# A change to a kernel

A Trainium2 kernel in Tile for eight cores. Each change is traced through the code before it is run; then its result is given, and at the end why.

## The inputs

From the reference program:

~~~python
kernel_name = 'mk_macaron_d1_jaxref_r8_c31123'
_drawn_inputs = setup_float32
def setup_float32(seed: int=0):
    np.random.seed(seed)
    _w = jnp.asarray
    def _L0_attn_setup():
        import jax, jax.numpy as jnp
        import numpy as np
        HIDDEN = 128
        HEADS = 16
        HEAD_DIM = HIDDEN // HEADS
        key = jax.random.key(0)
        ks = jax.random.split(key, 9)
        s = 1.0 / np.sqrt(HIDDEN)
        def lin(kw, kb):
            W = jax.random.uniform(kw, (HIDDEN, HIDDEN), jnp.float32, -s, s)
            b = jax.random.uniform(kb, (HIDDEN,), jnp.float32, -s, s)
            return (W, b)
        Wq, bq = lin(ks[0], ks[1])
        Wk, bk = lin(ks[2], ks[3])
        Wv, bv = lin(ks[4], ks[5])
        Wo, bo = lin(ks[6], ks[7])
        x = jax.random.normal(ks[8], (2, 256, HIDDEN), jnp.float32)
        return {'x': x, 'Wq': Wq, 'bq': bq, 'Wk': Wk, 'bk': bk, 'Wv': Wv, 'bv': bv, 'Wo': Wo, 'bo': bo}
    _L0_attn_in = _L0_attn_setup()
    def _L0_ffn_setup():
        import jax, jax.numpy as jnp
        import numpy as np
        K = 2
        key = jax.random.key(0)
        ks = jax.random.split(key, 7)
        B, S, D, E = (2, 256, 128, 8)
        H = 4 * D
        sd = 1.0 / np.sqrt(D)
        sh = 1.0 / np.sqrt(H)
        return {'x': jax.random.normal(ks[0], (B, S, D), jnp.float32), 'Wr': jax.random.normal(ks[1], (D, E), jnp.float32) * sd, 'br': jax.random.normal(ks[2], (E,), jnp.float32) * sd, 'W1': jax.random.normal(ks[3], (E, D, H), jnp.float32) * sd, 'b1': jax.random.normal(ks[4], (E, H), jnp.float32) * sd, 'W2': jax.random.normal(ks[5], (E, H, D), jnp.float32) * sh, 'b2': jax.random.normal(ks[6], (E, D), jnp.float32) * sh}
    _L0_ffn_in = _L0_ffn_setup()
    _d = {'L0_attn_x': _L0_attn_in['x'], 'L0_attn_Wq': _L0_attn_in['Wq'], 'L0_attn_bq': _L0_attn_in['bq'], 'L0_attn_Wk': _L0_attn_in['Wk'], 'L0_attn_bk': _L0_attn_in['bk'], 'L0_attn_Wv': _L0_attn_in['Wv'], 'L0_attn_bv': _L0_attn_in['bv'], 'L0_attn_Wo': _L0_attn_in['Wo'], 'L0_attn_bo': _L0_attn_in['bo'], 'L0_ffn_Wr': _L0_ffn_in['Wr'], 'L0_ffn_br': _L0_ffn_in['br'], 'L0_ffn_W1': _L0_ffn_in['W1'], 'L0_ffn_b1': _L0_ffn_in['b1'], 'L0_ffn_W2': _L0_ffn_in['W2'], 'L0_ffn_b2': _L0_ffn_in['b2']}
    _x0 = _d['L0_attn_x']
    _d['L0_attn_x'] = jax.random.normal(jax.random.fold_in(jax.random.key(0), 1), (8, 512, 128), dtype=_x0.dtype)
    del _x0
    return _d
def setup_float32(seed=0):
    import zlib
    import numpy as np
    out = dict(_drawn_inputs(seed))
    spreads = {}
    factors = {'L0_attn_Wq': 2.751, 'L0_attn_bq': 8.0, 'L0_attn_Wk': 2.67, 'L0_attn_bk': 8.0}
    for name, (base, spread) in spreads.items():
        noise = np.random.default_rng([zlib.crc32(name.encode()), seed]).standard_normal(out[name].shape)
        drawn = base * np.exp(spread * noise) if base else spread * noise
        out[name] = jnp.asarray(drawn.astype(out[name].dtype))
    for name, factor in factors.items():
        out[name] = (out[name] * factor).astype(out[name].dtype)
    return out
def setup_inputs():
    return {k: jnp.asarray(v).astype(jnp.bfloat16) for k, v in setup_float32(0).items()}
~~~

## The kernel

This version passes the check below.

~~~python
import contextlib
import numpy as np
from concourse import mybir, bass
F32 = mybir.dt.float32
BF = mybir.dt.bfloat16
I32 = mybir.dt.int32
ACTF = mybir.ActivationFunctionType
OP = mybir.AluOpType
AX = mybir.AxisListType
ET = mybir.EngineType
P = 128
E = 8
S = 512
SCALE = float(1.0 / np.sqrt(8))
BOUND = 60.0
def input_shard_spec():
    return {"L0_attn_x": (("core_a", "core_b", "hbm"), None, None)}
def run(first, *others):
    while True:
        for _ in range(first[1]):
            try:
                next(first[0])
            except StopIteration:
                return
        for gen, n in others:
            for _ in range(n):
                next(gen, None)
def kernel(tc, ins, outs):
    nc = tc.nc
    out = outs[0]
    g = lambda n: ins["L0_" + n]
    with (
        tc.sbuf_pool(name="const", bufs=1) as cp,
        tc.sbuf_pool(name="big", bufs=1) as bp,
        tc.sbuf_pool(name="work", bufs=2) as wp,
        contextlib.ExitStack() as stack,
    ):
        stack.enter_context(tc.block(schedule_with_timeline_sim=True))
        nc.scalar.preload_act_table_set("natural_log_exp_and_others")
        BANKS = {"up": 3, "S": 3, "ph": 2, "ch": 1, "acc": 1, "po": 1, "acc3": 1, "acc4": 1, "up4": 2}
        phases = []
        def ps(tag, shape, dt=F32, name=None):
            pool = phases[-1]["outer" if "outer" in phases[-1] and tag in ("ph", "ch", "acc") else "pool"]
            return pool.tile(list(shape), dt, name=name or tag, tag=tag, bufs=BANKS[tag])
        xs = bp.tile([P, 4, P], BF, name="xs")
        nc.sync.dma_start(out=xs[:], in_=g("attn_x")[0].rearrange("(p c) d -> p c d", c=4))
        ident = cp.tile([P, P], BF, name="ident")
        identf = cp.tile([P, P], F32, name="identf")
        warm = cp.tile([P, 512], BF, name="warm")
        b2p = cp.tile([P, P], BF, name="b2p")
        brow = cp.tile([P, P], BF, name="brow")
        onesb = cp.tile([P, P], BF, name="onesb")
        eps = cp.tile([P, 1], F32, name="eps")
        nc.vector.memset(ident[:], 1.0)
        nc.vector.memset(warm[:], 0.0)
        nc.vector.memset(eps[:], 1e-5)
        nc.vector.memset(b2p[:], 0.0)
        nc.vector.memset(brow[:], 0.0)
        nc.vector.memset(onesb[:], 1.0)
        wr = cp.tile([P, E], BF, name="wr")
        brb = cp.tile([P, E], BF, name="brb")
        w1 = bp.tile([P, E, 512], BF, name="w1")
        w2 = bp.tile([P, E, 4, P], BF, name="w2")
        w1v = g("ffn_W1").rearrange("e d h -> d e h")
        w2v = g("ffn_W2").rearrange("e (p c) d -> p e c d", c=4)
        w1b = bp.tile([P, E, 512], BF, name="w1b")
        nc.scalar.dma_start(out=w1b[0:1], in_=warm[0:1].unsqueeze(1).to_broadcast([1, E, 512]))
        nc.scalar.dma_start(out=w1[0:1], in_=g("ffn_b1")[:, :].rearrange("(o e) h -> o e h", o=1))
        nc.scalar.dma_start(out=wr[:], in_=g("ffn_Wr")[:, :])
        nc.scalar.dma_start(out=brb[:], in_=g("ffn_br")[:].partition_broadcast(P))
        nc.scalar.dma_start(out=b2p[0:8], in_=g("ffn_b2")[:, :])
        for i in range(4):
            es = slice(2 * i, 2 * i + 2)
            nc.sync.dma_start(out=w1[1:P, es], in_=w1v[1:P, es])
            nc.sync.dma_start(out=w1b[1:P, es], in_=w1v[0:1, es].to_broadcast([P - 1, 2, 512]))
            nc.sync.dma_start(out=w2[:, es], in_=w2v[:, es])
        wqkvo = bp.tile([P, 4, P], BF, name="wqkvo")
        bvb = cp.tile([P, P], BF, name="bvb")
        bob = cp.tile([P, P], BF, name="bob")
        for i, n in enumerate(["Wq", "Wk", "Wv", "Wo"]):
            nc.sync.dma_start(out=wqkvo[:, i], in_=g("attn_" + n)[:, :])
        nc.sync.dma_start(out=brow[0:1], in_=g("attn_bq")[:].rearrange("(o p) -> o p", o=1))
        nc.sync.dma_start(out=brow[1:2], in_=g("attn_bk")[:].rearrange("(o p) -> o p", o=1))
        nc.sync.dma_start(out=bvb[:], in_=g("attn_bv")[:].partition_broadcast(P))
        nc.sync.dma_start(out=bob[:], in_=g("attn_bo")[:].partition_broadcast(P))
        sel = cp.tile([P, E, P], BF, name="sel")
        vaug = bp.tile([P, 4, 16, 9], BF, name="vaug")
        oslow = bp.tile([P, 4, P], BF, name="oslow")
        x1 = bp.tile([P, 4, P], F32, name="x1")
        x1b = bp.tile([P, 4, P], F32, name="x1b")
        x2 = bp.tile([P, 4, P], F32, name="x2")
        kT = bp.tile([P, S], BF, name="kT")
        qc = bp.tile([P, S], BF, name="qc")
        qm = bp.tile([P, 16, S], BF, name="qm")
        fin = bp.tile([P, 4, P], BF, name="fin")
        wrc = cp.tile([P, E], F32, name="wrc")
        bT = cp.tile([P, 2], F32, name="bT")
        wT = bp.tile([P, 4, P], BF, name="wT")
        w1c = bp.tile([P, E, 512], BF, name="w1c")
        mx = cp.tile([P, 4], F32, name="mx")
        flag = cp.tile([P, 1], I32, name="flag")
        is0 = cp.tile([P, 1], F32, name="is0")
        not0 = cp.tile([P, 1], F32, name="not0")
        nc.vector.memset(is0[:], 0.0)
        nc.vector.memset(is0[0:1], 1.0)
        nc.vector.memset(not0[:], 1.0)
        nc.vector.memset(not0[0:1], 0.0)
        def prep_w1(e, eng):
            eng.tensor_tensor(w1c[:, e], w1[:, e], w1b[:, e], OP.subtract)
        def ln_stats(src, n):
            st = wp.tile([P, n, 6], F32, name=f"st{n}")
            mv = wp.tile([P, n, 2], F32, name=f"mv{n}")
            for c in range(n):
                nc.vector.bn_stats(st[:, c], src[:, c])
            for c in range(n):
                nc.vector.bn_aggr(mv[:, c], st[:, c])
            lv = wp.tile([P, n], F32, name=f"lv{n}")
            nc.scalar.activation(lv[:], mv[:, :, 1], ACTF.Ln, bias=eps[:])
            rs = wp.tile([P, n], F32, name=f"rs{n}")
            nc.scalar.activation(rs[:], lv[:], ACTF.Exp, scale=-0.5)
            return rs, mv
        def normalized(src, n, rs, mv):
            xn = wp.tile([P, n, P], BF, name=f"xn{n}")
            for c in range(n):
                nc.vector.tensor_scalar(xn[:, c], src[:, c], mv[:, c, 0:1], rs[:, c:c + 1], OP.subtract, OP.mult)
            return xn
        def transposed(xn, n, pivot, name):
            pt = ps("ch", (P, n * P), BF, "pt")
            for c in range(n):
                nc.tensor.transpose(pt[:, c * P:(c + 1) * P], xn[:, c], ident[:])
            xT = wp.tile([P, n * P], BF, name=name + str(n))
            if pivot:
                nc.vector.tensor_scalar(xT[:], pt[:], not0[:], is0[:], OP.mult, OP.add)
            else:
                nc.vector.tensor_copy(xT[:], pt[:])
            return xT
        def router_in(src, n, f32):
            pt = ps("ch", (P, n * P), F32 if f32 else BF, "ptr")
            for c in range(n):
                nc.tensor.transpose(pt[:, c * P:(c + 1) * P], src[:, c], (identf if f32 else ident)[:])
            xT = wp.tile([P, n * P], F32, name=f"xT{n}{f32}")
            if f32:
                nc.vector.tensor_copy(xT[:], pt[:])
            else:
                nc.scalar.copy(xT[:], pt[:])
            return xT
        def router(xT, n, rs, res):
            pr = ps("ch", (P, n, E), F32, "pr")
            for c in range(n):
                nc.tensor.matmul(pr[:, c], xT[:, c * P:(c + 1) * P], wrc[:], start=True, stop=True)
            bc = [P, n, E]
            sc = wp.tile(bc, F32, name=f"sc{n}")
            m8 = wp.tile([P, n, 8], F32, name=f"m8{n}")
            ex = wp.tile(bc, F32, name=f"ex{n}")
            sm = wp.tile([P, n], F32, name=f"sm{n}")
            for c in range(n):
                nc.vector.scalar_tensor_tensor(sc[:, c], pr[:, c], rs[:, c:c + 1], brb[:], OP.mult, OP.add)
            for c in range(n):
                nc.vector.max(m8[:, c], sc[:, c])
            nc.vector.tensor_tensor(ex[:], sc[:], m8[:, :, 0:1].to_broadcast(bc), OP.subtract)
            nc.scalar.activation(ex[:], ex[:], ACTF.Exp)
            for c in range(n):
                nc.vector.scalar_tensor_tensor(ex[:, c], sc[:, c], m8[:, c, 1:2], ex[:, c], OP.is_ge, OP.mult)
            nc.vector.tensor_reduce(out=sm[:], in_=ex[:], axis=AX.X, op=OP.add)
            nc.vector.reciprocal(sm[:], sm[:])
            w = wp.tile(bc, F32, name=f"w{n}", bufs=3)
            nc.vector.scalar_tensor_tensor(w[:], ex[:], 0.5, sm[:].unsqueeze(2).to_broadcast(bc), OP.mult, OP.mult)
            res["w"] = w
            yield
        def ffn(res, n, src, dst, act, phtag="ph", accs=("acc",), off=0):
            N = n * P
            kk = 512 // N
            w1v4 = w1c[:].rearrange("p e (i k) -> p e i k", k=4)
            hts, box = {}, {"u": 0, "y": 0}
            sums = [wp.tile([P, n, P], F32, name=f"sums{n}{i}") for i in range(3 - n)]
            def up(e):
                hts[e] = hT = wp.tile([P, 4, N], BF, name=f"hT{n}", bufs=4)
                for k0 in range(0, 4, kk):
                    ph = ps(phtag, (P, kk, N), F32, "ph")
                    for k in range(kk):
                        nc.tensor.matmul(ph[:, k], w1v4[:, e, :, k0 + k], res["xo"][:, off * P:off * P + N], start=True, stop=True)
                    d = hT[:, k0:k0 + kk]
                    if box["u"] in act if isinstance(act, set) else box["u"] * act[0] % act[1] < act[0]:
                        nc.scalar.activation(d, ph[:], ACTF.Relu)
                    else:
                        nc.vector.tensor_scalar(d, ph[:], 0.0, None, OP.max)
                    box["u"] += 1
                    yield
            def down(e):
                if e % 2 == 0:
                    y = box["yt"] = ps(accs[box["y"] % len(accs)], (P, 2, n, P), F32, "y")
                    box["y"] += 1
                y = box["yt"]
                for k in range(4):
                    for c in range(n):
                        nc.tensor.matmul(y[:, e % 2, c], hts[e][:, k, c * P:(c + 1) * P], w2[:, e, k],
                                         start=(e % 2 == 0 and k == 0 and c == 0), stop=False, skip_group_check=True)
                nc.tensor.matmul(y[:, e % 2], sel[:, e], b2p[:].unsqueeze(1).to_broadcast([P, n, P]),
                                 start=False, stop=True, skip_group_check=True)
            def combine(e0):
                m, last = len(sums), e0 + 2 == E
                for e in (e0, e0 + 1):
                    for c in range(n):
                        acc = sums[0 if last else e % m][:, c]
                        y, w = box["yt"][:, e % 2, c], res["w"][:, off + c, e:e + 1]
                        if m == 2 and e == 1:
                            nc.vector.tensor_scalar(acc, y, w, None, OP.mult)
                        else:
                            nc.vector.scalar_tensor_tensor(dst[:, c] if e == E - 1 else acc, y, w,
                                                           acc if e else src[:, c], OP.mult, OP.add)
                if m == 2 and e0 + 4 == E:
                    nc.vector.tensor_tensor(sums[0][:], sums[0][:], sums[1][:], OP.add)
            for e in range(E):
                yield from up(e)
                if e:
                    down(e - 1)
                    yield
                if e and e % 2 == 0:
                    while "w" not in res:
                        yield
                    combine(e - 2)
                    yield
            down(E - 1)
            combine(E - 2)
            yield
        def weights(res):
            wgp = wp.tile([P, 2, P], BF, name="wgp")
            nc.gpsimd.memset(wgp[:], 0.0)
            while "w" not in res:
                yield
            nc.vector.tensor_copy(wgp[:, :, 0:E], res["w"][:])
            pw = ps("ch", (P, 256), BF, "pw")
            for c in range(2):
                nc.tensor.transpose(pw[:, c * P:(c + 1) * P], wgp[:, c], ident[:])
            res["wgT"] = wgT = wp.tile([P, 256], BF, name="wgT")
            nc.vector.tensor_copy(wgT[:], pw[:])
            yield
            res["wb"] = wb = wp.tile([P, E, 256], BF, name="wb")
            for e in range(0, E, 2):
                pb = ps("up", (P, 2, 256), F32, "pb")
                for i in range(2):
                    nc.tensor.matmul(pb[:, i], sel[:, e + i], wgT[:], start=True, stop=True)
                nc.vector.tensor_tensor(wb[:, e:e + 2, 0:P], pb[:, :, 0:P], res["xo"][:, 0:P].unsqueeze(1).to_broadcast([P, 2, P]),
                                        OP.mult)
                nc.scalar.copy(wb[:, e:e + 2, P:256], pb[:, :, P:256])
                yield
        def ffn_weighted(res, off, src, dst, act):
            ts = slice(off * P, (off + 1) * P)
            w1v4 = w1c[:].rearrange("p e (i k) -> p e i k", k=4)
            order, hts = range(E), {}
            acc = ps("acc", (P, P), F32, "acc")
            nc.tensor.matmul(acc[:], res["wgT"][:, ts], b2p[:], start=True, stop=False, skip_group_check=True)
            def down(e):
                for k in range(4):
                    nc.tensor.matmul(acc[:], hts[e][:, k], w2[:, e, k], start=False, stop=(k == 3 and e == order[-1]),
                                     skip_group_check=True)
            for i, e in enumerate(order):
                wt = res["wb"][:, e, ts]
                hts[e] = hT = wp.tile([P, 4, P], BF, name="hT1", bufs=4)
                ph = ps("ph", (P, 4, P), F32, "ph")
                for k in range(4):
                    nc.tensor.matmul(ph[:, k], w1v4[:, e, :, k], wt if act else res["xo"][:, ts], start=True, stop=True)
                if act:
                    nc.scalar.activation(hT[:], ph[:], ACTF.Relu)
                else:
                    nc.vector.scalar_tensor_tensor(hT[:], ph[:], 0.0, wt.unsqueeze(1).to_broadcast([P, 4, P]), OP.max, OP.mult)
                yield
                if i:
                    down(order[i - 1])
                    yield
            down(order[-1])
            nc.vector.tensor_tensor(dst[:, 0], acc[:], src[:, 0], OP.add)
            yield
        def head(src, n, f32, res):
            xT = router_in(src, n, f32)
            if not f32:
                yield
            rs, mv = ln_stats(src, n)
            if not f32:
                yield
            xn = normalized(src, n, rs, mv)
            if f32:
                yield
            res["xo"] = transposed(xn, n, True, f"xo{f32}")
            if not f32:
                yield
            yield from router(xT, n, rs, res)
        def hp(gen):
            while True:
                with tc.high_priority():
                    try:
                        next(gen)
                    except StopIteration:
                        return
                yield
        def drain(gen):
            for _ in gen:
                pass
        def qkv(c0, n, late=False):
            N = n * P
            cs = slice(c0, c0 + n)
            ts = slice(c0 * P, c0 * P + N)
            src = x1[:, cs]
            rs, mv = ln_stats(src, n)
            nc.gpsimd.tensor_tensor(x1b[:, cs], src, bob[:].unsqueeze(1).to_broadcast([P, n, P]), OP.add)
            xn = normalized(src, n, rs, mv)
            yield
            anT = transposed(xn, n, False, "anT")
            yield
            pq = ps("ch", (P, 2, N), F32, "pq")
            nc.tensor.matmul(pq[:, 0], wT[:, 0], anT[:], start=True, stop=True)
            nc.tensor.matmul(pq[:, 1], wT[:, 1], anT[:], start=True, stop=True)
            nc.scalar.activation(qc[:, ts], pq[:, 0], ACTF.Identity, bias=bT[:, 0:1])
            nc.vector.tensor_scalar(kT[:, ts], pq[:, 1], bT[:, 1:2], None, OP.add)
            pv = ps("ch", (P, n, P), F32, "pv")
            for c in range(n):
                nc.tensor.matmul(pv[:, c], anT[:, c * P:(c + 1) * P], wT[:, 2], start=True, stop=True)
            if not late:
                masks(c0, n, 0, 4)
            nc.vector.tensor_tensor(vaug[:, cs, :, 0:8], pv[:].rearrange("p c (h d) -> p c h d", d=8),
                                    bvb[:].rearrange("p (h d) -> p h d", d=8).unsqueeze(1).to_broadcast([P, n, 16, 8]),
                                    OP.add)
            if not late:
                masks(c0, n, 4, 16)
            yield
        def masks(c0, n, lo, hi):
            ts = slice(c0 * P, (c0 + n) * P)
            for h0 in range(lo, hi, 4):
                nc.vector.tensor_tensor(qm[:, h0:h0 + 4, ts], qc[:, ts].unsqueeze(1).to_broadcast([P, 4, n * P]),
                                        hmask[:, h0:h0 + 4, 0:n * P], OP.mult)
        def bounds(h):
            ts = slice(h * 256, (h + 1) * 256)
            sq = wp.tile([P, 2, 256], BF, name="sq")
            nc.vector.tensor_tensor(sq[:, 0], qc[:, ts], qc[:, ts], OP.mult)
            nc.vector.tensor_tensor(sq[:, 1], kT[:, ts], kT[:, ts], OP.mult)
            pn = ps("ch", (P, 2, 256), F32, "pn")
            nc.tensor.matmul(pn[:], hblk[:].rearrange("p h d -> p (h d)"), sq[:], start=True, stop=True)
            nc.vector.tensor_reduce(out=mx[:, 2 * h:2 * h + 2], in_=pn[:], axis=AX.X, op=OP.max)
        def check():
            m2 = wp.tile([P, 2], F32, name="m2")
            nc.vector.tensor_tensor(m2[:], mx[:, 0:2], mx[:, 2:4], OP.max)
            okb = wp.tile([P, 1], BF, name="okb")
            nc.vector.tensor_tensor(m2[:, 0:1], m2[:, 0:1], m2[:, 1:2], OP.mult)
            nc.vector.tensor_scalar(okb[:], m2[:, 0:1], BOUND * BOUND * 8.0, None, OP.is_le)
            pf = ps("ch", (P, 1), F32, "pf")
            nc.tensor.matmul(pf[:], onesb[:], okb[:], start=True, stop=True)
            nc.vector.tensor_scalar(flag[:], pf[:], 127.5, None, OP.is_lt)
        class Attn:
            def __init__(self, c0, n, bank, o0, width):
                self.c0, self.n, self.bank, self.o0, self.width, self.pend = c0, n, bank, o0, width, []
            def scores(self, kc, hs):
                n = self.n
                pT = wp.tile([P, len(hs), n * P], BF, name=f"pT{n}", bufs=12)
                sp = ps("S", (P, len(hs), n * P), F32, "sp")
                for i, h in enumerate(hs):
                    nc.tensor.matmul(sp[:, i], kT[:, kc * P:(kc + 1) * P], qm[:, h, self.c0 * P:(self.c0 + n) * P],
                                     start=True, stop=True)
                nc.scalar.activation(pT[:], sp[:], ACTF.Exp, scale=SCALE)
                return kc, hs, pT
            def values(self, kc, hs, pT):
                first = "po" not in self.bank
                if first:
                    self.bank["po"] = ps("po", (P, self.width, 16, 9), F32)
                for i, h in enumerate(hs):
                    for c in range(self.n):
                        nc.tensor.matmul(self.bank["po"][:, self.o0 + c, h], pT[:, i, c * P:(c + 1) * P], vaug[:, kc, h],
                                         start=first, stop=(kc == 3), skip_group_check=True)
                        first = False
            def steps(self, kcs, last=False):
                m = 4 // self.n
                u = 0
                for h0 in range(0, 16, m):
                    for kc in kcs:
                        self.pend.append(self.scores(kc, list(range(h0, h0 + m))))
                        if len(self.pend) > 4:
                            self.values(*self.pend.pop(0))
                        u += 1
                        if u % 2 == 0:
                            yield
                if last:
                    for u in self.pend:
                        self.values(*u)
                    yield
            def project(self):
                n, po = self.n, self.bank["po"][:, self.o0:self.o0 + self.n]
                cs = slice(self.c0, self.c0 + n)
                ri = wp.tile([P, n, 16], F32, name=f"ri{n}")
                nc.vector.reciprocal(ri[:], po[:, :, :, 8])
                on = wp.tile([P, n, P], BF, name=f"on{n}")
                nc.vector.tensor_tensor(on[:].rearrange("p c (h d) -> p c h d", d=8), po[:, :, :, 0:8],
                                        ri[:].unsqueeze(3).to_broadcast([P, n, 16, 8]), OP.mult)
                nc.vector.copy_predicated(on[:], flag[:].unsqueeze(2).to_broadcast([P, n, P]), oslow[:, cs])
                yield
                pt = ps("ch", (P, n * P), BF, "pto")
                for c in range(n):
                    nc.tensor.transpose(pt[:, c * P:(c + 1) * P], on[:, c], ident[:])
                oT = wp.tile([P, n * P], BF, name=f"oT{n}")
                nc.vector.tensor_copy(oT[:], pt[:])
                yield
                pa = ps("ch", (P, n, P), F32, "pa")
                for c in range(n):
                    nc.tensor.matmul(pa[:, c], oT[:, c * P:(c + 1) * P], wT[:, 3], start=True, stop=True)
                nc.vector.tensor_tensor(x2[:, cs], pa[:], x1b[:, cs], OP.add)
        def exact_attention():
            with tc.For_i(0, 4, 1) as c:
                with tc.For_i(0, 16, 1) as h:
                    qh = wp.tile([P, P], BF, name="qh")
                    nc.vector.tensor_scalar(qh[:], qc[:, bass.ds(c * P, P)], hsel[:, bass.ds(h, 1)], None, OP.mult)
                    vh = wp.tile([P, 4, 8], BF, name="vh")
                    nc.vector.tensor_copy(vh[:], vaug[:, :, bass.ds(h, 1), 0:8].rearrange("p k o d -> p k (o d)"))
                    sp = ps("S", (P, S), F32, "sps")
                    nc.tensor.matmul(sp[:], qh[:], kT[:], start=True, stop=True)
                    m = wp.tile([P, 1], F32, name="m")
                    nc.vector.tensor_reduce(out=m[:], in_=sp[:], axis=AX.X, op=OP.max)
                    nc.vector.tensor_scalar(m[:], m[:], -SCALE, None, OP.mult)
                    pr = wp.tile([P, S], BF, name="prs")
                    rsum = wp.tile([P, 1], F32, name="rsum")
                    nc.scalar.activation(pr[:], sp[:], ACTF.Exp, scale=SCALE, bias=m[:], accum_out=rsum[:])
                    pt = ps("ch", (P, S), BF, "pts")
                    for kc in range(4):
                        nc.tensor.transpose(pt[:, kc * P:(kc + 1) * P], pr[:, kc * P:(kc + 1) * P], ident[:])
                    pT = wp.tile([P, S], BF, name="pTs")
                    nc.vector.tensor_copy(pT[:], pt[:])
                    po = ps("ch", (P, 8), F32, "pos")
                    for kc in range(4):
                        nc.tensor.matmul(po[:], pT[:, kc * P:(kc + 1) * P], vh[:, kc], start=(kc == 0), stop=(kc == 3))
                    nc.vector.reciprocal(rsum[:], rsum[:])
                    nc.vector.tensor_scalar(oslow[:].rearrange("p c d -> p (c d)")[:, bass.ds(c * P + h * 8, 8)], po[:],
                                            rsum[:], None, OP.mult)
        A, B = {}, {}
        hsel = cp.tile([P, 16], F32, name="hsel")
        hblk = cp.tile([P, 16, 8], BF, name="hblk")
        hmask = cp.tile([P, 16, 256], BF, name="hmask")
        outer = stack.enter_context(tc.psum_pool(name="ps0", bufs=1, reuse_waits="tile"))
        with tc.psum_pool(name="ps1", bufs=1, reuse_waits="tile") as pool:
            phases.append({"outer": outer, "pool": pool})
            hA, hB = head(xs[:, 0:2], 2, False, A), head(xs[:, 2:4], 2, False, B)
            with tc.manual_schedule(engines={ET.PE, ET.Activation, ET.DVE, ET.Pool}):
                nc.gpsimd.affine_select(out=ident[:], in_=ident[:], pattern=[[-1, P]], compare_op=OP.is_equal,
                                        fill=0.0, base=0, channel_multiplier=1)
                nc.gpsimd.tensor_copy(sel[:], ident[:, 0:E].unsqueeze(2).to_broadcast([P, E, P]))
                pwarm = ps("acc", (P, 512), F32, "pwarm")
                def keep_warm(n):
                    for _ in range(n):
                        nc.tensor.matmul(pwarm[:], warm[:, :P], warm[:], start=True, stop=True)
                keep_warm(6)
                next(hA)
                keep_warm(5)
                next(hA)
                next(hA)
                keep_warm(2)
                prep_w1(0, nc.vector)
                pcw = ps("po", (P, E), F32, "pcw")
                nc.tensor.matmul(pcw[:], onesb[:], wr[:], start=True, stop=True)
                nc.vector.scalar_tensor_tensor(wrc[:], pcw[:], -1.0 / P, wr[:], OP.mult, OP.add)
                prep_w1(1, nc.vector)
                fA = ffn(A, 2, xs[:, 0:2], x1[:, 0:2], (7, 8), "up", ("acc", "po"))
                next(fA)
                next(fA)
                prep_w1(2, nc.gpsimd)
                next(hA)
                prep_w1(3, nc.vector)
                first = nc.vector.tensor_reduce(out=hsel[:], in_=ident[:].rearrange("p (h d) -> p h d", d=8), axis=AX.X, op=OP.add)
            next(hB)
            next(hB)
            def rest_of_prologue():
                for e in range(4, 8):
                    with tc.issue_after(first.ins):
                        prep_w1(e, nc.gpsimd if e in (4, 6, 7) else nc.vector)
                    yield
                    yield
                nc.gpsimd.tensor_copy(hmask[:], hsel[:].unsqueeze(2).to_broadcast([P, 16, 256]))
                nc.gpsimd.tensor_copy(identf[:], ident[:])
                nc.gpsimd.memset(vaug[:], 1.0)
                nc.gpsimd.memset(oslow[:], 0.0)
                nc.gpsimd.tensor_copy(hblk[:], hsel[:].unsqueeze(2).to_broadcast([P, 16, 8]))
                yield
                pb1 = ps("ch", (P, P), BF, "pb1")
                nc.tensor.transpose(pb1[:], brow[:], ident[:])
                nc.vector.tensor_copy(bT[:], pb1[:, 0:2])
                yield
                ptw = ps("ch", (P, 512), BF, "ptw")
                for i in range(4):
                    nc.tensor.transpose(ptw[:, i * P:(i + 1) * P], wqkvo[:, i], ident[:])
                nc.scalar.copy(wT[:].rearrange("p i o -> p (i o)"), ptw[:])
                yield
            rp = rest_of_prologue()
            wB = weights(B)
            for _ in range(8):
                next(fA)
                next(fA)
                next(rp, None)
                next(rp, None)
                next(hB, None)
            drain(hB)
            next(wB)
            run((fA, 2), (rp, 2))
            drain(rp)
            drain(wB)
            fB0 = ffn_weighted(B, 0, xs[:, 2:3], x1[:, 2:3], True)
            fB1 = ffn_weighted(B, 1, xs[:, 3:4], x1[:, 3:4], False)
            for _ in range(3):
                next(fB0)
        ordered = lambda: contextlib.nullcontext()
        bank01, bank2 = {}, {}
        a0, a1, a2 = Attn(0, 2, bank01, 0, 3), Attn(2, 1, bank01, 2, 3), Attn(3, 1, bank2, 0, 1)
        C, D, F = {}, {}, {}
        def chain(a, c0, n, res):
            yield from a.project()
            yield from head(x2[:, c0:c0 + n], n, True, res)
        def second(c0, n, res, act, *tags):
            while "xo" not in res:
                yield
            yield from ffn(res, n, x2[:, c0:c0 + n], fin[:, c0:c0 + n], act, *tags)
        ch0, ch1, ch2 = hp(chain(a0, 0, 2, C)), hp(chain(a1, 2, 1, D)), hp(chain(a2, 3, 1, F))
        fC = second(0, 2, C, {0, 4, 8, 10, 11, 13, 14, 15})
        fD, fF = second(2, 1, D, (3, 4), "ph", ("acc3",)), second(3, 1, F, (5, 8), "up4", ("acc4", "acc", "ch", "acc3"))
        with tc.psum_pool(name="ps2b", bufs=1, reuse_waits="tile") as pool:
            phases.append({"outer": outer, "pool": pool})
            run((hp(qkv(0, 2)), 1), (fB0, 3))
            a0s = a0.steps([0, 1])
            run((fB0, 4), (a0s, 1))
            run((hp(qkv(2, 1, True)), 1), (fB1, 4), (a0s, 1))
            run((fB1, 6), (a0s, 1))
            q3 = hp(qkv(3, 1, True))
            next(q3)
            bounds(0)
            masks(2, 1, 0, 16)
            drain(a0s)
            a0s, a1s = a0.steps([2]), a1.steps([0, 1, 2])
            run((q3, 1), (a0s, 1))
            drain(a0s)
            a0s = a0.steps([3], True)
            next(a0s)
            bounds(1)
            next(a0s)
            masks(3, 1, 0, 16)
            next(a0s)
            check()
            next(a0s)
            val = nc.values_load(flag[0:1, 0:1], engines=[ET.PE, ET.Activation, ET.DVE, ET.Pool, ET.SP],
                                 min_val=0, max_val=1)
            with tc.If(val != 0):
                exact_attention()
            drain(a0s)
            run((a1s, 1), (ch0, 1))
            run((a1.steps([3], True), 1), (ch0, 1), (fC, 1))
            run((a2.steps([0, 1, 2, 3], True), 1), (ch0, 1), (ch1, 1), (fC, 2))
            next(ch2)
        with tc.psum_pool(name="ps3", bufs=1, reuse_waits="tile") as pool:
            phases.append({"outer": outer, "pool": pool})
            drain(ch1)
            while next(ch2, 0) != 0:
                next(fC, None)
                next(fD, None)
                next(fD, None)
            run((fC, 2), (fD, 2))
            run((fD, 3), (fF, 1))
            drain(fF)
        ov = out[:, :, :].rearrange("r (p c) d -> p r c d", c=4)
        for h in range(2):
            recv = bp.tile([P, E, 2, P], BF, name=f"recv{h}")
            for lo, hi in (((0, 2),), ((0, 1), (1, 2)))[h]:
                part = recv[:, :, lo:hi]
                with tc.collective(replica_groups=[list(range(8))], shared_outs=[part], sems=1) as cc:
                    (rsem,) = cc.sems
                    cc.remote_dma_broadcast_einops(part, fin[:, 2 * h + lo:2 * h + hi], remote_sem=rsem,
                                                   repeat="R p c d -> S p R c d")
                    cc.wait_inc(rsem, 16, acquire=[part])
            nc.sync.dma_start(out=ov[:, :, 2 * h:2 * h + 2], in_=recv[:])
~~~

## The check

Each version is built for the chip and then run in the instruction-level simulator with its race detector on. The run must end, and the outputs must be finite and agree with the reference within bounds. A version can fail by a data race, a semaphore race, a deadlock, NaN or inf, wrong values, a read of memory that it has not written, or a refusal by the build. The simulator fills memory that was never written with NaN and refuses most reads of bytes that still belong to an earlier tile. Tile gives a tile its slot at its first write; tiles of one tag take their slots in the order in which the code first writes them, while other ready work may be reordered; a deadlock over slots is found when the kernel is built.

## Change 1, to the kernel above

~~~diff
--- before.py
+++ after.py
@@ -353,7 +353,8 @@
                 pT = wp.tile([P, len(hs), n * P], BF, name=f"pT{n}", bufs=12)
                 sp = ps("S", (P, len(hs), n * P), F32, "sp")
                 for i, h in enumerate(hs):
-                    nc.tensor.matmul(sp[:, i], kT[:, kc * P:(kc + 1) * P], qm[:, h, self.c0 * P:(self.c0 + n) * P],
+                    rows = slice(h // 4 * 32, h // 4 * 32 + 32)
+                    nc.tensor.matmul(sp[:, i], kT[rows, kc * P:(kc + 1) * P], qm[rows, h, self.c0 * P:(self.c0 + n) * P],
                                      start=True, stop=True)
                 nc.scalar.activation(pT[:], sp[:], ACTF.Exp, scale=SCALE)
                 return kc, hs, pT
@@ -371,7 +372,9 @@
                 u = 0
                 for h0 in range(0, 16, m):
                     for kc in kcs:
-                        self.pend.append(self.scores(kc, list(range(h0, h0 + m))))
+                        i0 = h0 // m
+                        hh = i0 % 4 * 4 + i0 // 4 * m
+                        self.pend.append(self.scores(kc, list(range(hh, hh + m))))
                         if len(self.pend) > 4:
                             self.values(*self.pend.pop(0))
                         u += 1
~~~

### Trace

1. Hunk one, in `Attn.scores`: adds `rows = slice(h // 4 * 32, h // 4 * 32 + 32)` and cuts both matmul operands, `kT` and `qm`, from 128 partitions to 32. The output `sp[:, i]` (tag "S", 3 banks) keeps its shape. Hunk two, in `Attn.steps`: the head group passed to `scores` becomes `hh..hh+m-1`, with `i0 = h0 // m` and `hh = i0 % 4 * 4 + i0 // 4 * m`. `pend`, `u` and the yields stay.

2. Does the new order visit each head once? For a0, n=2 and m=2: h0=0,2,4,6,8,10,12,14 gives i0=0..7 and hh=0,4,8,12,2,6,10,14. The pairs are {0,1},{4,5},{8,9},{12,13},{2,3},{6,7},{10,11},{14,15}, all sixteen heads. For a1 and a2, n=1 and m=4: i0=0..3 gives hh=0,4,8,12 with four heads each. Every head appears once per kc.

3. Do the 32 rows contain the whole nonzero part of a head? `hsel` reduces `ident` viewed as "p (h d)" with d=8, so hsel[p,h] is 1 exactly for p in 8h..8h+7. `hmask` copies it and `masks` multiplies `qc` by it, so `qm[:, h]` is zero elsewhere. h=0 has rows 0..31 and needs 0..7. h=6 has rows 32..63 and needs 48..55. h=15 has rows 96..127 and needs 120..127. The dropped products are all zeros, so each score keeps its value.

4. Are the operands legal? Stationary `kT[rows, 128 columns]` is [32,128]; moving `qm[rows, h, ...]` is [32,256] or [32,128]; both start at the same partition, 0, 32, 64 or 96. The Trainium skill's tensor engine page gives those four row starts, and recommends slicing both operands at partitions 32i:32i+32. The output starts at partition 0 with 128 partitions, column tile 0. The page's fourfold row packing with K=32 includes the start at 96. Both operands are bf16 in SBUF.

5. Can two row tiles write one PSUM bank together? The Trainium skill's PSUM page says different row tiles may not access one bank at the same time, and issue order on the queue alone does not exclude that. For m=2, `sp` is [128,2,256] fp32, 2048 bytes: one bank. Its two heads are hh and hh+1; with hh even inside a group of four, h // 4 is equal: {2,3} both 0, {14,15} both 3. For m=4, {4,5,6,7} all give 1. Thus one tile has one row tile. The old order would also have kept pairs together; the new one makes consecutive tiles change row tile, across different banks.

6. What about a bank's reuse by another row tile? Tag S has three slots. Tile 4 takes the slot of tile 1, possibly with other rows. Its first write must follow the release of tile 1, which depends on `nc.scalar.activation(pT[:], sp[:], ...)`, and that read waits on both matmuls of tile 1. The earlier row tile has finished writing by then. The `values` matmuls use all 128 rows and run beside these, but write the "po" bank, a separate live tile.

7. Do the reordered heads read `qm` before it is masked? a0's second group now reads heads 4 and 5. `qkv(0, 2)` traces `masks(c0, n, 0, 4)` and `masks(c0, n, 4, 16)` before its final yield, and the first `run` exhausts that generator before `a0.steps([0, 1])` exists. a1 begins after `masks(2, 1, 0, 16)`, a2 after `masks(3, 1, 0, 16)`. Tile orders reads after those writes.

8. Does accumulation in "po" survive? `values` starts only with the first matmul into each `po` tile: for `bank01` a0, kc=0, heads {0,1}, unchanged, and for `bank2` a2, kc=0, heads {0,1,2,3}, unchanged. Every other (c,h) column range first lands on clear bits and overwrites, then adds for later kc. The list `hs` travels with `pT`, so `vaug[:, kc, h]` and the output index use the true head.

9. Do slot counts shift? For a0.steps([0,1]) there are still 8×2=16 units, pend keeps four, and a yield comes every second unit. pT (12 buffers) and S allocations follow the same sequence, so no new slot cycle arises.

10. Forecast: no fault found. The riskiest new access is the row-tiled write into `sp` banks. It closes because `hh` keeps each tile within one quadrant and the Exp read stands between two uses of a bank. The start at partition 96 is the remaining small risk at build.

Verdict before the run: it passes the check (chance of passing: 90 in 100).

### Result

The version passed the check.

## Why change 1 passed

A near version read memory that it had not written, or went out of bounds:

~~~text
concourse.bass_interp.WorkerFailure: Worker process crashed during simulation: 1 (exit code 1), 2 (exit code 1), 3 (exit code 1), 4 (exit code 1), 5 (exit code 1), 6 (exit code 1), 7 (exit code 1), 8 (exit code 1)
Worker 1 raised RuntimeError: Attempt to read data for psum tensor sp_635 (id: 48) accessed memory that's potentially conflicting with
- y_463 (line 44, id: 31)
(The other workers' errors are in this exception's `raised`, and on stderr.)
~~~

From that version to this one:

~~~diff
--- before.py
+++ after.py
@@ -355,5 +355,5 @@
                 for i, h in enumerate(hs):
                     rows = slice(h // 4 * 32, h // 4 * 32 + 32)
-                nc.tensor.matmul(sp[:, i], kT[rows, kc * P:(kc + 1) * P], qm[rows, h, self.c0 * P:(self.c0 + n) * P],
+                    nc.tensor.matmul(sp[:, i], kT[rows, kc * P:(kc + 1) * P], qm[rows, h, self.c0 * P:(self.c0 + n) * P],
                                      start=True, stop=True)
                 nc.scalar.activation(pT[:], sp[:], ACTF.Exp, scale=SCALE)
~~~

The new operands drop 96 of 128 partitions from each score, and a0's head pairs are visited in another order. `hsel` reduces `ident` in blocks of 8, so after `masks` the slice `qm[:, h]` is nonzero only in partitions 8h to 8h+7; `h // 4 * 32` opens the 32 rows that contain them, so only zero products go.

The sharper risk is PSUM: the PSUM page of the Trainium skill forbids different row tiles from accessing one bank at once. `hh = i0 % 4 * 4 + i0 // 4 * m` keeps every "S" tile that `scores` writes inside one group of four heads, and the Exp read stands between two uses of a bank. The simulator's pass is not proof about that chip hazard.

The near version shows what the indent of the matmul does. Below the loop, it ran once per tile, for the last `i`: `sp[:, 1]` for m=2, `sp[:, 3]` for m=4. `nc.scalar.activation(pT[:], sp[:], ACTF.Exp, scale=SCALE)` still reads every column. The message names the read of `sp_635` and the bytes of `y_463`, an FFN accumulator whose bank `sp` likely reuses. Inside the loop each `sp[:, i]` is written before the read. The rule comes from the message and the stated check: most reads of bytes still belonging to an earlier tile are refused.

The trace in hindsight. The forecast was right. Step 3 decided the values: zeros outside the 32 rows. Step 5 closes the chip hazard inside each tile, with one row tile per tile. Step 5 is false in "the new one makes consecutive tiles change row tile": `for kc in kcs` is the inner loop, so under `a0.steps([0, 1])` the row tile changes only after every two tiles, and under `[0, 1, 2]` after every three; only single-entry `kcs` change it at each tile. Its finding stands, since each tile has its own bank until release. The pass settles the build doubt about a start at partition 96 in step 10. The trace never states that the loop writes every column that Exp reads, which is the point the near version broke. No step rested on left-out lines.

To carry over. When matmul operands are cut to row tiles inside a loop, check that the matmul still runs for every column of the PSUM tile that the next instruction reads whole, and that writes of one tiling mode into one bank and quadrant share a row tile unless a wait or an explicit drain stands between them.
